# A change to a kernel

A Trainium2 kernel in Tile for eight cores. Each change is traced through the code before it is run; then its result is given, and at the end why.

## The inputs

From the reference program:

~~~python
kernel_name = 'mk_adj_preln_d1_adj_768_a9e594'
def setup_float32(seed: int = 0):
    np.random.seed(seed)
    _w = jnp.asarray
    def _rec_inputs():
        import jax
        import jax.numpy as jnp
        _gk = jax.random.key(0)
        x = -0.0004039 + 1 * jax.random.normal(jax.random.fold_in(_gk, 1), (128, 64, 768), jnp.float32)
        _a = jax.random.bernoulli(jax.random.fold_in(_gk, 2), 0.0625, (128, 64, 64))
        _a = jnp.logical_or(_a, jnp.swapaxes(_a, -1, -2))
        _a = jnp.logical_or(_a, jnp.eye(64, dtype=bool))
        _af = _a.astype(jnp.float32)
        adj = _af
        return x, adj
    x, adj = _rec_inputs()
    def _L0_gnn_setup():
        import jax, jax.numpy as jnp
        import numpy as np
        B, S, H, L = (32, 512, 768, 2)
        def _layer_norm(z, a, b, eps=0.001):
            mu = jnp.mean(z, axis=-1, keepdims=True)
            sigma = jnp.std(z, axis=-1, keepdims=True, ddof=1)
            return (z - mu) / (sigma + eps) * a + b
        key = jax.random.key(0)
        ks = jax.random.split(key, 6)
        hidden_state = jax.random.normal(ks[0], (B, S, H), dtype=jnp.float32)
        adjacency_matrix = (jax.random.uniform(ks[1], (B, S, S)) < 0.2).astype(jnp.float32)
        W_left = 0.05 * jax.random.normal(ks[2], (L, H, H), dtype=jnp.float32)
        W_right = 0.05 * jax.random.normal(ks[3], (L, H, H), dtype=jnp.float32)
        W_lin = 0.05 * jax.random.normal(ks[4], (L, H, H), dtype=jnp.float32)
        b_lin = jnp.zeros((L, H), dtype=jnp.float32)
        ln_a = jnp.ones((L, H), dtype=jnp.float32)
        ln_b = jnp.zeros((L, H), dtype=jnp.float32)
        return {'hidden_state': hidden_state, 'adjacency_matrix': adjacency_matrix, 'W_left': W_left, 'W_right': W_right, 'W_lin': W_lin, 'b_lin': b_lin, 'ln_a': ln_a, 'ln_b': ln_b}
    _L0_gnn_all = _L0_gnn_setup()
    _L0_gnn_in = {k: v for k, v in _L0_gnn_all.items() if k in ('W_left', 'W_right', 'W_lin', 'b_lin', 'ln_a', 'ln_b', )}
    del _L0_gnn_all
    return {
        "x": x,
        "adj": adj,
        "L0_gnn_W_left": _L0_gnn_in["W_left"],
        "L0_gnn_W_right": _L0_gnn_in["W_right"],
        "L0_gnn_W_lin": _L0_gnn_in["W_lin"],
        "L0_gnn_b_lin": _L0_gnn_in["b_lin"],
        "L0_gnn_ln_a": _L0_gnn_in["ln_a"],
        "L0_gnn_ln_b": _L0_gnn_in["ln_b"],
    }
def setup_inputs():
    return {k: jnp.asarray(v).astype(jnp.bfloat16) for k, v in setup_float32(0).items()}
~~~

## The kernel

This version passes the check below.

~~~python
import math
from contextlib import ExitStack
from concourse import bass, mybir
from concourse.libnrt import (
    PhysicalAddress,
    get_dma_mask_from_physical,
    logical_to_physical_core_id,
)
from concourse.masks import make_identity
BF = mybir.dt.bfloat16
F32 = mybir.dt.float32
ACT = mybir.ActivationFunctionType
ALU = mybir.AluOpType
P = 128
D = 768
KC = 6
S = 64
NT = 8
VIA_DRAM = {0, 1, 2, 3}
SPLIT_FROM = 5
N_WARM = 9
def input_shard_spec():
    s = ("core_a", "core_b", "hbm")
    return {"x": (s, None, None), "adj": (s, None, None)}
def kernel(tc, ins, outs):
    nc = tc.nc
    x = ins["x"][:, :, :].rearrange("b s d -> (b s) d").rearrange("(t p) d -> p t d", p=P)
    adj = ins["adj"]
    wl_d, wr_d, wn_d = (ins["L0_gnn_" + k] for k in ("W_left", "W_right", "W_lin"))
    b_d, a_d, lb_d = (ins["L0_gnn_" + k] for k in ("b_lin", "ln_a", "ln_b"))
    out_v = (
        outs[0][:, :, :]
        .rearrange("b s d -> (b s) d")
        .rearrange("(r t p) d -> p r t d", r=8, p=P)
    )
    temper = 1.0 / math.sqrt(D)
    with (
        tc.sbuf_pool(name="const", bufs=1) as cp,
        tc.sbuf_pool(name="work", bufs=2) as wp,
        tc.psum_pool(name="pbig", bufs=4) as pbig,
        tc.psum_pool(name="pq", bufs=3) as pq,
        tc.psum_pool(name="pu", bufs=1) as pu,
        tc.tile_pool(name="dram", bufs=1, space=bass.MemoryType.DRAM) as dp,
    ):
        warm = cp.tile([P, 2], F32, name="warm")
        nc.vector.memset(warm[:], 0.0)
        nc.scalar.activation(warm[:], warm[:], ACT.Exp)
        ident = cp.tile([P, P], BF, name="ident")
        make_identity(nc, ident[:])
        dummy = cp.tile([P, 512], BF, name="dummy")
        nc.vector.memset(dummy[:], 0.0)
        half = cp.tile([P, 1], F32, name="half")
        nhalf = cp.tile([P, 1], F32, name="nhalf")
        nc.gpsimd.memset(half[:], 0.5)
        nc.gpsimd.memset(nhalf[:], -0.5)
        xt = cp.tile([P, NT, D], BF, name="xt")
        wq = [cp.tile([P, 2, KC, D], BF, name=f"wq{l}") for l in range(2)]
        wt = [cp.tile([P, KC, D], BF, name=f"wt{l}") for l in range(2)]
        ws = [cp.tile([P, 2, 4, 3, 384], BF, name=f"ws{l}") for l in range(2)]
        def load_w(dst, src):
            nc.sync.dma_start(out=dst, in_=src.rearrange("(c p) h -> p c h", p=P))
        def load_wt(l):
            nc.sync.dma_start_transpose(out=wt[l][:], in_=wn_d[l])
        adj_t = cp.tile([P, 4, P], BF, name="adj_t")
        adj_n = cp.tile([P, NT, S], BF, name="adj_n")
        lnrow = cp.tile([2 * KC, P], BF, name="lnrow")
        bias_bc = cp.tile([P, 2, D], BF, name="bias_bc")
        a1_bc = cp.tile([P, D], BF, name="a1_bc")
        b1_bc = cp.tile([P, D], BF, name="b1_bc")
        def bcast(ap):
            return ap.unsqueeze(0).to_broadcast([P, D])
        for t in range(2):
            nc.sync.dma_start(out=xt[:, t, :], in_=x[:, t, :])
        load_w(wq[0][:, 0, :, :384], wl_d[0][:, :384])
        load_w(wq[0][:, 0, :, 384:], wl_d[0][:, 384:])
        load_w(wq[0][:, 1], wr_d[0])
        nc.sync.dma_start(out=xt[:, 2:4, :], in_=x[:, 2:4, :])
        adj_r = adj[:, :, :].rearrange("(a m) i j -> a i m j", a=2)
        adj_nr = adj[:, :, :].rearrange("(t a) j i -> a j t i", a=2)
        load_wt(0)
        for a in range(2):
            nc.sync.dma_start(
                out=adj_t[a * S : (a + 1) * S].rearrange("i g (b j) -> i (g b) j", b=2),
                in_=adj_r[a],
            )
        for a in range(2):
            nc.sync.dma_start(out=adj_n[a * S : (a + 1) * S], in_=adj_nr[a])
        nc.sync.dma_start(out=xt[:, 4:, :], in_=x[:, 4:, :])
        def first_stats(ts):
            res = []
            for t in ts:
                mv = wp.tile([P, 2], F32, name="mv0", bufs=4)
                st = wp.tile([P, 2, 6], F32, name="st0")
                for j in range(2):
                    nc.vector.bn_stats(st[:, j, :], xt[:, t, j * 384 : (j + 1) * 384])
                nc.vector.bn_aggr(mv[:], st[:])
                rs = wp.tile([P, 1], F32, name="rs0", bufs=4)
                nc.vector.tensor_scalar_add(rs[:], mv[:, 1:2], 1e-5)
                nc.gpsimd.tensor_tensor(rs[:], rs[:], nhalf[:], op=ALU.pow)
                res.append((t, mv, rs))
            return res
        def first_shift(stats):
            res = []
            for t, mv, rs in stats:
                nm = wp.tile([P, 1], F32, name="nm0", bufs=4)
                nc.vector.scalar_tensor_tensor(
                    nm[:], mv[:, 0:1], -1.0, rs[:], op0=ALU.mult, op1=ALU.mult
                )
                res.append((t, rs, nm))
            return res
        def first_relu(t, rs, nm):
            h = wp.tile([P, D], BF, name="h0", bufs=2)
            nc.scalar.activation(h[:], xt[:, t, :], ACT.Relu, bias=nm[:], scale=rs[:])
            return h
        def head_norms():
            mv = [wp.tile([P, 2], F32, name="mv0", bufs=4) for _ in range(2)]
            st = [wp.tile([P, 2, 6], F32, name="st0") for _ in range(2)]
            rs = [wp.tile([P, 1], F32, name="rs0", bufs=4) for _ in range(2)]
            h = [wp.tile([P, D], BF, name="h0", bufs=2) for _ in range(2)]
            dg = [wp.tile([P, P], BF, name="dg", bufs=2) for _ in range(2)]
            def bn(t, j):
                nc.vector.bn_stats(st[t][:, j, :], xt[:, t, j * 384 : (j + 1) * 384])
            def center(t):
                nc.vector.bn_aggr(mv[t][:], st[t][:])
                nc.vector.tensor_scalar_add(rs[t][:], mv[t][:, 1:2], 1e-5)
                nc.gpsimd.tensor_tensor(rs[t][:], rs[t][:], nhalf[:], op=ALU.pow)
                nc.vector.tensor_scalar(
                    h[t][:], xt[:, t, :], mv[t][:, 0:1], 0.0, op0=ALU.subtract, op1=ALU.max
                )
            def diag(t):
                nc.vector.tensor_scalar_mul(dg[t][:], ident[:], rs[t][:])
            bn(0, 0)
            bn(0, 1)
            center(0)
            bn(1, 0)
            diag(0)
            bn(1, 1)
            yield h[0], dg[0]
            center(1)
            diag(1)
            yield h[1], dg[1]
        def head_flip(h, dg, hT, pool, name):
            for i in range(3):
                c0 = 2 * i
                pt = pool.tile([P, 512], F32, name=name)
                for c in range(2):
                    nc.tensor.matmul(
                        pt[:, c * P : (c + 1) * P],
                        h[:, (c0 + c) * P : (c0 + c + 1) * P],
                        dg[:],
                        start=True,
                        stop=True,
                    )
                dst = hT[:, c0 : c0 + 2]
                src = pt[:, :256].rearrange("p (c t) -> p c t", c=2)
                if i == 1:
                    nc.vector.tensor_copy(dst, src)
                else:
                    nc.scalar.copy(dst, src)
        def dma_flip(h, hT):
            nc.sync.dma_start_transpose(out=hT, in_=h[:])
        adjT = cp.tile([P, NT, S], BF, name="adjT")
        mask = cp.tile([P, NT, 2, S], BF, name="mask")
        lnT = cp.tile([P, 2 * KC], F32, name="lnT")
        def masks():
            pt = pq.tile([P, 512], F32, name="q")[:].bitcast(BF)
            for g in range(4):
                nc.tensor.transpose(pt[:, g * P : (g + 1) * P], adj_t[:, g, :], ident[:])
            ln = pt[:, 4 * P : 4 * P + 2 * KC]
            nc.tensor.transpose(ln, lnrow[:], ident[: 2 * KC, : 2 * KC])
            nc.vector.tensor_copy(
                adjT[:].rearrange("p (a g) i -> p g a i", a=2),
                pt[:, : 4 * P].rearrange("p (g a i) -> p g a i", g=4, a=2),
            )
            nc.vector.tensor_copy(lnT[:], ln)
            for b in range(2):
                r = slice(b * S, (b + 1) * S)
                nc.gpsimd.affine_select(
                    out=mask[r, :, 1, :], in_=adjT[r], pattern=[[0, NT], [-1, S]],
                    compare_op=ALU.is_ge, fill=0.0, base=0, channel_multiplier=1,
                )
                nc.gpsimd.affine_select(
                    out=mask[r, :, 0, :], in_=adj_n[r], pattern=[[0, NT], [1, S]],
                    compare_op=ALU.is_gt, fill=0.0, base=0, channel_multiplier=-1,
                )
        cnt = {"hl": 0, "et": 0}
        def q_part(l, hT, ps, b, sides):
            v = ps[:].rearrange("p (m a s i) -> p m a s i", m=2, a=2, s=2)
            for s in sides:
                for m in range(2):
                    c = (2 * b + m) * P
                    for k in range(KC):
                        nc.tensor.matmul(
                            v[:, m, :, s, :],
                            wq[l][:, 1 - s, k, c : c + P],
                            hT[:, k, :].rearrange("p (a i) -> p a i", a=2),
                            start=k == 0,
                            stop=k == KC - 1,
                        )
        def q_evac(q, ps, b, dve=False):
            dst = q[:, b * 512 : (b + 1) * 512]
            if dve:
                nc.vector.tensor_copy(dst, ps[:])
            else:
                nc.scalar.copy(dst, ps[:])
        def q_bank(l, hT, q, b, dve=False):
            ps = pq.tile([P, 512], F32, name="q")
            q_part(l, hT, ps, b, (1, 0))
            q_evac(q, ps, b, dve)
        def weight_sum(l, w, i, k, eng):
            def blk(o, c):
                return wq[l][:, w, 3 * c + k, o * 384 : (o + 1) * 384]
            d = ws[l][:, w, :, k, :]
            a, b, op = (
                (blk(1, 0), blk(1, 1), ALU.add),
                (d[:, 0], blk(0, 0), ALU.subtract),
                (blk(0, 0), blk(1, 0), ALU.subtract),
                (blk(0, 1), d[:, 1], ALU.subtract),
            )[i]
            eng.tensor_tensor(d[:, i], a, b, op=op)
        def weight_sum_all(l, w, i, eng):
            v = wq[l][:, w].rearrange("p (c k) (o x) -> p o c k x", c=2, o=2)
            d = ws[l][:, w]
            a, b, op = (
                (v[:, 1, 0], v[:, 1, 1], ALU.add),
                (d[:, 0], v[:, 0, 0], ALU.subtract),
                (v[:, 0, 0], v[:, 1, 0], ALU.subtract),
                (v[:, 0, 1], d[:, 1], ALU.subtract),
            )[i]
            eng.tensor_tensor(d[:, i], a, b, op=op)
        def token_sums(hs, eng):
            tt = wp.tile([P, 4, 3, P], BF, name="tt", bufs=2)
            lo = [h[:, 0:3, :] for h in hs]
            hi = [h[:, 3:6, :] for h in hs]
            eng.tensor_tensor(tt[:, 0], lo[1], lo[0], op=ALU.subtract)
            eng.tensor_tensor(tt[:, 1], hi[1], tt[:, 0], op=ALU.subtract)
            eng.tensor_tensor(tt[:, 3], hi[0], tt[:, 1], op=ALU.subtract)
            eng.tensor_tensor(tt[:, 2], hi[1], lo[1], op=ALU.subtract)
            return tt
        class Wino:
            def __init__(self, l, w, hs, tt, qs, pool, name):
                self.l, self.w, self.hs, self.tt, self.qs = l, w, hs, tt, qs
                self.x, self.y, self.v = (
                    pool.tile([P, 512], F32, name=name)[:, :384] for _ in range(3)
                )
            def a(self, o, c):
                return wq[self.l][:, self.w, 3 * c : 3 * c + 3, o * 384 : (o + 1) * 384]
            def s(self, i):
                return ws[self.l][:, self.w, i]
            def b(self, c, t):
                return self.hs[t][:, 3 * c : 3 * c + 3, :]
            def mm(self, dst, a, b, first=True):
                for m in range(3):
                    for k in range(3):
                        nc.tensor.matmul(
                            dst[:, m * P : (m + 1) * P],
                            a[:, k, m * P : (m + 1) * P],
                            b[:, k, :],
                            start=first and m == 0 and k == 0,
                            stop=m == 2 and k == 2,
                            skip_group_check=not first,
                        )
            def put(self, o, t, a, b):
                dst = self.qs[t][:].rearrange("p (c a s i) -> p c a s i", c=KC, a=2, s=2)
                shape = dict(m=3, a=2)
                nc.vector.tensor_tensor(
                    dst[:, 3 * o : 3 * o + 3, :, 1 - self.w, :],
                    a.rearrange("p (m a i) -> p m a i", **shape),
                    b.rearrange("p (m a i) -> p m a i", **shape),
                    op=ALU.add,
                )
            def keep(self):
                kept = wp.tile([P, 384], F32, name="kept", bufs=4)
                nc.scalar.copy(kept[:], self.x)
                return kept[:]
            def p1(self):
                self.mm(self.x, self.a(0, 0), self.b(0, 0))
                self.u1 = self.keep()
            def p2(self):
                self.mm(self.y, self.a(0, 1), self.b(1, 0))
            def put11(self):
                self.put(0, 0, self.u1, self.y)
            def p4(self):
                self.mm(self.v, self.a(1, 1), self.tt[:, 3])
            def p6(self):
                self.mm(self.x, self.s(1), self.tt[:, 1], False)
            def keep2(self):
                self.u2 = self.keep()
            def p5(self):
                self.mm(self.y, self.s(0), self.tt[:, 0])
            def p7(self):
                self.mm(self.x, self.s(2), self.tt[:, 2], False)
                self.u3 = self.keep()
            def put2(self):
                self.put(1, 1, self.u3, self.y)
                self.put(1, 0, self.u3, self.v)
            def p3(self):
                self.mm(self.y, self.s(3), self.b(1, 1), False)
                self.put(0, 1, self.u2, self.y)
        def hlin_mm(l, hT, j, ks=range(KC), ps=None):
            if ps is None:
                ps = pbig.tile([P, 512], F32, name="big")
            for k in ks:
                nc.tensor.matmul(
                    ps[:, :384],
                    hT[:, k, :],
                    wt[l][:, k, j * 384 : (j + 1) * 384],
                    start=k == 0,
                    stop=k == KC - 1,
                )
            return ps
        def hlin_add(l, ps, ht, j):
            r = slice(j * 384, (j + 1) * 384)
            nc.vector.tensor_tensor(ht[:, r], ps[:, :384], bias_bc[:, l, r], op=ALU.add)
        def hlin_half(l, hT, ht, j):
            hlin_add(l, hlin_mm(l, hT, j), ht, j)
        def hlin_new():
            ht = hlins[cnt["hl"] % 4]
            cnt["hl"] += 1
            return ht
        def hlin_of(l, hT):
            ht = hlin_new()
            for j in range(2):
                hlin_half(l, hT, ht, j)
            return ht
        def u_of(ts, hTs, qs):
            for i in range(len(ts)):
                qv = qs[i][:].rearrange("p (k a c) -> p k a c", k=KC, a=2)
                for k in range(KC - 1, -1, -1):
                    for a in range(2):
                        for h in range(2):
                            r = slice(a * S + h * 32, a * S + h * 32 + 32)
                            c = slice(h * 32, h * 32 + 96)
                            nc.tensor.matmul(
                                up[r, i, c],
                                hTs[i][:, k, r],
                                qv[:, k, a, c],
                                start=k == KC - 1,
                                stop=k == 0,
                            )
            return up[:].rearrange("p t (s i) -> p t s i", s=2)
        def softmax_of(ts, up, between=None):
            e = exp_of(ts, up)
            if between:
                between()
            return weights_of(ts, e)
        def exp_of(ts, up):
            return exp_act(ts, exp_in(ts, up))
        def exp_in(ts, up):
            n = len(ts)
            um = wp.tile([P, 2, 2, S], F32, name="um")
            nc.vector.tensor_tensor(
                um[:, :n], up[:, :n], mask[:, ts[0] : ts[0] + n], op=ALU.mult
            )
            us = wp.tile([P, 2, S], F32, name="us")
            nc.vector.tensor_tensor(us[:, :n], um[:, :n, 0, :], um[:, :n, 1, :], op=ALU.add)
            return us
        def exp_act(ts, us):
            n = len(ts)
            e = wp.tile([P, 2, S], BF, name="e")
            nc.scalar.activation(e[:, :n], us[:, :n], ACT.Exp, scale=temper)
            return e
        def weights_of(ts, e):
            res = []
            for i in range(len(ts)):
                et = ets[cnt["et"] % NE]
                cnt["et"] += 1
                for a in range(2):
                    r = slice(a * S, (a + 1) * S)
                    nc.vector.tensor_tensor(
                        et[r, a * S : (a + 1) * S], e[r, i], adjT[r, ts[i]], op=ALU.mult
                    )
                res.append(et)
            return res
        def ctx_stats(et, hl):
            st = wp.tile([P, 2, 6], F32, name="st")
            mv = wp.tile([P, 2], F32, name="mv", bufs=4)
            sm = wp.tile([P, 1], F32, name="sm", bufs=4)
            sg = wp.tile([P, 1], F32, name="sg", bufs=4)
            pss = [None, None]
            for j in (1, 0):
                pss[j] = pbig.tile([P, 512], F32, name="big")
                nc.tensor.matmul(
                    pss[j][:, : 384 + j],
                    et[:],
                    hl[:, j * 384 : (j + 1) * 384 + j],
                    start=True,
                    stop=True,
                )
                nc.vector.bn_stats(st[:, j, :], pss[j][:, :384])
            nc.vector.bn_aggr(mv[:], st[:])
            nc.gpsimd.tensor_tensor(sg[:], mv[:, 1:2], half[:], op=ALU.pow)
            nc.vector.tensor_scalar(
                sm[:], pss[1][:, 384:385], 1e-10, 1e-3, op0=ALU.add, op1=ALU.mult
            )
            return pss, mv, sm, sg
        def ctx_scale(stt):
            pss, mv, sm, sg = stt
            nc.vector.scalar_tensor_tensor(
                sm[:], sg[:], math.sqrt(D / (D - 1)), sm[:], op0=ALU.mult, op1=ALU.add
            )
            rs = wp.tile([P, 1], F32, name="rs", bufs=4)
            nc.vector.reciprocal(rs[:], sm[:])
            return rs
        def ctx_shift(stt, rs):
            nm = wp.tile([P, 1], F32, name="nm", bufs=4)
            nc.vector.scalar_tensor_tensor(
                nm[:], stt[1][:, 0:1], -1.0, rs[:], op0=ALU.mult, op1=ALU.mult
            )
            return nm
        def ctx_scale_shift(stt):
            rs = ctx_scale(stt)
            return rs, ctx_shift(stt, rs)
        def ctx_norm(stt, rs, nm):
            nt = wp.tile([P, D], BF, name="n", bufs=4)
            for j in range(2):
                nc.scalar.activation(
                    nt[:, j * 384 : (j + 1) * 384], stt[0][j][:, :384], ACT.Identity,
                    bias=nm[:], scale=rs[:],
                )
            return nt
        def relu_ln(raw, hT2):
            for k in range(KC):
                nc.scalar.activation(
                    hT2[:, k, :], raw[:, k, :], ACT.Relu,
                    bias=lnT[:, KC + k : KC + k + 1], scale=lnT[:, k : k + 1],
                )
        def final_mul(nt):
            nc.vector.tensor_tensor(nt[:], nt[:], a1_bc[:], op=ALU.mult)
        def final_bias(nt, eng=nc.vector):
            eng.tensor_tensor(nt[:], nt[:], b1_bc[:], op=ALU.add)
        def final_add(t, nt):
            o = cp.tile([P, D], BF, name=f"o{t}")
            nc.vector.scalar_tensor_tensor(
                o[:], nt[:], 0.0, xt[:, t, :], op0=ALU.max, op1=ALU.add
            )
            return o[:]
        def final(t, nt):
            final_mul(nt)
            final_bias(nt)
            return final_add(t, nt)
        def fast_scale(stt, halves=(0, 1)):
            pss, mv = stt[0], stt[1]
            t1 = wp.tile([P, D], F32, name="fa", bufs=1)
            for j in halves:
                r = slice(j * 384, (j + 1) * 384)
                nc.vector.scalar_tensor_tensor(
                    t1[:, r], pss[j][:, :384], mv[:, 0:1], a1_bc[:, r],
                    op0=ALU.subtract, op1=ALU.mult,
                )
            return t1, ctx_scale(stt)
        def fast_out(t, t1, rs, c0, w):
            r = slice(c0, c0 + w)
            t2 = wp.tile([P, w], BF, name=f"fb{w}", bufs=2)
            o = cp.tile([P, w], BF, name=f"o{t}_{c0}")
            nc.vector.scalar_tensor_tensor(
                t2[:], t1[:, r], rs[:], b1_bc[:, r], op0=ALU.mult, op1=ALU.add
            )
            nc.vector.scalar_tensor_tensor(
                o[:], t2[:], 0.0, xt[:, t, r], op0=ALU.max, op1=ALU.add
            )
            return o[:]
        hT1 = [wp.tile([P, KC, 2 * P], BF, name="hT", bufs=6) for _ in range(4)]
        hT2 = [None] * 4
        def view(hTs, t):
            return hTs[t // 2][:, :, (t % 2) * P : (t % 2 + 1) * P]
        PIECES = [(t, 0, D) for t in range(NT - 1)] + [(NT - 1, 0, 384), (NT - 1, 384, 384)]
        rooms = [
            [wq[0][:].rearrange("p a k d -> p (a k d)"), 0],
            [ws[0][:].rearrange("p a i k d -> p (a i k d)"), 0],
            [wt[0][:].rearrange("p k d -> p (k d)"), 0],
        ]
        parts = []
        n_sems = 0
        for i, (t, _, w) in enumerate(PIECES):
            split = [(1, 3), (4, 4)] if t >= SPLIT_FROM else [(1, 7)]
            row = []
            for r0, nr in split:
                if t in VIA_DRAM:
                    slots = dp.tile([nr, P, w], BF, name=f"recv{i}_{r0}")[:]
                else:
                    for room in rooms:
                        if room[1] + nr * w <= room[0].shape[-1]:
                            break
                    slots = room[0][:, room[1] : room[1] + nr * w]
                    slots = slots.rearrange("p (r w) -> p r w", w=w)
                    room[1] += nr * w
                row.append((r0, nr, slots, n_sems))
                n_sems += 1
            parts.append(row)
        cell = {}
        def open_exchange(stack):
            cell["cc"] = stack.enter_context(
                tc.collective(
                    replica_groups=[list(range(8))],
                    shared_outs=[part[2] for row in parts for part in row],
                    sems=n_sems,
                )
            )
        def send(t, j, o):
            cc = cell["cc"]
            p = t + j
            _, c0, w = PIECES[p]
            via = t in VIA_DRAM
            for arm in tc.SwitchCoreId([mybir.EngineType.Pool, mybir.EngineType.SP], n=256):
                rank = arm.logical % 8
                root = logical_to_physical_core_id(arm.logical - rank, arm.node_id_4)
                if rank == 0:
                    nc.sync.dma_start(out=out_v[:, 0, t, c0 : c0 + w], in_=o)
                    for r0, nr, slots, sem in parts[p]:
                        total = 0
                        for r in range(r0, r0 + nr):
                            src = logical_to_physical_core_id(arm.logical + r, arm.node_id_4)
                            total += bin(get_dma_mask_from_physical(src % 128, root)).count("1")
                        cc.wait_entry_barrier(synchronizes=[slots])
                        cc.wait_inc(cc.sems[sem], total, acquire=[slots])
                        nc.sync.dma_start(
                            out=out_v[:, r0 : r0 + nr, t, c0 : c0 + w],
                            in_=slots.rearrange("r p f -> p r f") if via else slots,
                        )
                else:
                    pa = PhysicalAddress.from_phys(root)
                    r0, _, slots, sem = [q for q in parts[p] if q[0] <= rank][-1]
                    cc.remote_dma(
                        slots[rank - r0] if via else slots[:, rank - r0, :],
                        o,
                        remote_sem=cc.sems[sem],
                        pid=pa.pnc,
                        routing_id=pa.rid,
                        dma_engine_mask=get_dma_mask_from_physical(int(arm) % 128, root),
                    )
        def new_q():
            return wp.tile([P, 2 * KC * P], BF, name="q", bufs=4)
        with tc.manual_schedule(
            engines={
                mybir.EngineType.PE,
                mybir.EngineType.Pool,
                mybir.EngineType.DVE,
                mybir.EngineType.Activation,
                mybir.EngineType.SP,
            }
        ), ExitStack() as stack:
            up = pu.tile([P, 2, 2 * S], F32, name="u")
            nc.vector.memset(up[:], 0.0)
            pw = pbig.tile([P, 512], F32, name="big")
            for _ in range(N_WARM):
                nc.tensor.matmul(pw[:], dummy[:, :P], dummy[:], start=True, stop=True)
            heads = head_norms()
            NE = 4
            ets = [cp.tile([P, P], BF, name=f"et{i}") for i in range(NE)]
            hlins = [cp.tile([P, D + 1], BF, name=f"hl{i}") for i in range(4)]
            for t in ets:
                nc.gpsimd.memset(t[:], 0.0)
            for t in hlins:
                nc.gpsimd.memset(t[:, D : D + 1], 1.0)
            prev = stats = None
            todo = [[(w, i, k) for i in (0, 1, 3, 2) for k in range(3)] for w in range(2)]
            def jobs(n, w):
                for _ in range(n):
                    if todo[w]:
                        weight_sum(1, *todo[w].pop(0), (nc.gpsimd, nc.vector)[w])
            for ui in range(6):
                l, g = divmod(ui, 4)
                ts = [2 * g, 2 * g + 1]
                hs = [view(hT1 if l == 0 else hT2, t) for t in ts]
                qs = [new_q() for _ in ts]
                steps = []
                if ui == 0:
                    first = next(heads)
                    head_flip(*first, hs[0], pq, "q")
                    banks = [pq.tile([P, 512], F32, name="q") for _ in range(3)]
                    q_part(0, hs[0], banks[0], 0, (1,))
                    second = next(heads)
                    q_part(0, hs[0], banks[1], 1, (1,))
                    head_flip(*second, hs[1], pbig, "big")
                    q_part(0, hs[0], banks[2], 2, (1,))
                    nc.gpsimd.dma_start(out=bias_bc[:, 0, :], in_=bcast(b_d[0]))
                    nc.gpsimd.dma_start(out=lnrow[0:KC], in_=a_d[0].rearrange("(c p) -> c p", p=P))
                    nc.gpsimd.dma_start(out=lnrow[KC:], in_=lb_d[0].rearrange("(c p) -> c p", p=P))
                    banks += [pbig.tile([P, 512], F32, name="big") for _ in range(3)]
                    for b in range(3):
                        q_part(0, hs[1], banks[3 + b], b, (1,))
                    for b in range(6):
                        q_part(0, hs[b // 3], banks[b], b % 3, (0,))
                        q_evac(qs[b // 3], banks[b], b % 3)
                        if b == 1:
                            fs = first_stats([2, 3])
                    for f in first_shift(fs):
                        dma_flip(first_relu(*f), view(hT1, f[0]))
                    for i in (0, 1, 2):
                        weight_sum_all(0, 0, i, nc.vector)
                elif ui < 5:
                    left = Wino(l, 0, hs, tt, qs, pq, "q")
                    left.p1()
                    left.p2()
                    left.put11()
                    if ui == 1:
                        fs = first_stats([4, 5])
                        for k in range(3):
                            weight_sum(0, 1, 2, k, nc.gpsimd)
                    left.p4()
                    if stats:
                        nts = [ctx_norm(stats[0], sc[0], sh[0])]
                        us = exp_in(prev[1], uv)
                    else:
                        prev = (*prev[:2], weights_of(prev[1], e), prev[3])
                    if ui == 2:
                        fs += first_stats([7])
                    left.p6()
                    left.p5()
                    left.keep2()
                    if stats:
                        nts.append(ctx_norm(stats[1], sc[1], sh[1]))
                        e = exp_act(prev[1], us)
                        prev = (*prev[:2], weights_of(prev[1], e), prev[3])
                    right = Wino(l, 1, hs, tt, qs, pbig, "big")
                    right.p1()
                    right.p2()
                    right.put11()
                    if ui < 3:
                        fs = first_shift(fs)
                    left.p7()
                    left.put2()
                    if ui < 3:
                        for f in fs:
                            dma_flip(first_relu(*f), view(hT1, f[0]))
                    right.p4()
                    if ui == 1:
                        weight_sum_all(0, 1, 3, nc.vector)
                    else:
                        jobs(3, 1)
                    if stats:
                        raw = wp.tile([P, KC, 2 * P], BF, name="raw", bufs=1)
                        for k in range(2):
                            dma_flip(nts[k], raw[:, :, k * P : (k + 1) * P])
                    right.p6()
                    right.keep2()
                    right.p5()
                    left.p3()
                    if ui == 1:
                        fs = first_stats([6])
                        tt = token_sums([view(hT1, 4), view(hT1, 5)], nc.gpsimd)
                    else:
                        jobs(2, 0)
                    hl0 = hlin_new()
                    ps = hlin_mm(l, hs[0], 0)
                    hlin_add(l, ps, hl0, 0)
                    if 1 < ui < 4:
                        nxt = hT1 if ui < 3 else hT2
                        g = (ui + 1) % 4
                        tt = token_sums([view(nxt, 2 * g + k) for k in range(2)], nc.gpsimd)
                    right.p7()
                    ps = hlin_mm(l, hs[0], 1, ps=pq.tile([P, 512], F32, name="q"))
                    right.put2()
                    hlin_add(l, ps, hl0, 1)
                    right.p3()
                    if ui > 1:
                        jobs(3, 1)
                    hl1 = hlin_new()
                    ps = hlin_mm(l, hs[1], 0, ps=pq.tile([P, 512], F32, name="q"))
                    hlin_add(l, ps, hl1, 0)
                    stats = [ctx_stats(*p) for p in zip(prev[2], prev[3])]
                    jobs(4 if ui == 1 else 2, 0)
                    ps = hlin_mm(l, hs[1], 1, ps=pq.tile([P, 512], F32, name="q"))
                    hlin_add(l, ps, hl1, 1)
                    hls = [hl0, hl1]
                    if ui > 1:
                        hT2[ui - 2] = wp.tile([P, KC, 2 * P], BF, name="hT", bufs=6)
                        relu_ln(raw, hT2[ui - 2])
                    uv = u_of(ts, hs, qs)
                    sc, sh = zip(*[ctx_scale_shift(x_) for x_ in stats])
                    ets_ = None
                else:
                    us = exp_in(prev[1], uv)
                    nts = [ctx_norm(stats[0], sc[0], sh[0])]
                    e = exp_act(prev[1], us)
                    prev = (*prev[:2], weights_of(prev[1], e), prev[3])
                    nts.append(ctx_norm(stats[1], sc[1], sh[1]))
                    for step in range(6):
                        q_bank(l, hs[step // 3], qs[step // 3], step % 3, False)
                        if step == 0:
                            raw = wp.tile([P, KC, 2 * P], BF, name="raw", bufs=1)
                            for k in range(2):
                                dma_flip(nts[k], raw[:, :, k * P : (k + 1) * P])
                        if step == 1:
                            stats = [ctx_stats(*p) for p in zip(prev[2], prev[3])]
                            sc, sh = zip(*[ctx_scale_shift(x_) for x_ in stats])
                        if step == 3:
                            nts = [ctx_norm(*p) for p in zip(stats, sc, sh)]
                            open_exchange(stack)
                            for k in range(2):
                                final_mul(nts[k])
                                final_bias(nts[k])
                            send(prev[1][0], 0, final_add(prev[1][0], nts[0]))
                if ui == 0:
                    load_w(wq[1][:, 0], wl_d[1])
                    load_w(wq[1][:, 1], wr_d[1])
                if ui == 1:
                    load_wt(1)
                if ui == 2:
                    nc.gpsimd.dma_start(out=bias_bc[:, 1, :], in_=bcast(b_d[1]))
                    nc.gpsimd.dma_start(out=a1_bc[:], in_=bcast(a_d[1]))
                    nc.gpsimd.dma_start(out=b1_bc[:], in_=bcast(lb_d[1]))
                if ui == 0:
                    hl0 = hlin_new()
                    for j in range(2):
                        hlin_half(0, hs[0], hl0, j)
                        if j == 0:
                            masks()
                        weight_sum_all(0, 1, j, nc.vector)
                    for k in range(3):
                        weight_sum(0, 0, 3, k, nc.gpsimd)
                    uv = u_of(ts, hs, qs)
                    us = exp_in(ts, uv)
                    hl1 = hlin_new()
                    hls = [hl0, hl1]
                    hlin_half(0, hs[1], hl1, 0)
                    tt = token_sums([view(hT1, 2), view(hT1, 3)], nc.vector)
                    hlin_half(0, hs[1], hl1, 1)
                    e = exp_act(ts, us)
                    ets_ = None
                elif ui == 5:
                    hls = [hlin_of(l, hs[0])]
                    uv = u_of(ts, hs, qs)
                    send(prev[1][1], 0, final_add(prev[1][1], nts[1]))
                    ets_ = softmax_of(ts, uv)
                    hls.append(hlin_of(l, hs[1]))
                    hT2[3] = wp.tile([P, KC, 2 * P], BF, name="hT", bufs=6)
                    relu_ln(raw, hT2[3])
                prev = (l, ts, ets_, hls)
            pend = list(zip(prev[1], prev[2], prev[3]))
            late = []
            for t in range(4, NT):
                h = view(hT2, t)
                q = new_q()
                hl = hlin_new()
                q_bank(1, h, q, 0)
                stats = [ctx_stats(et, hl_) for _, et, hl_ in pend]
                for args in late:
                    send(*args)
                late = []
                if t == NT - 1:
                    f6 = fast_scale(stats[0])
                    q_bank(1, h, q, 1)
                    send(6, 0, fast_out(6, *f6, 0, D))
                    q_bank(1, h, q, 2)
                    ps1 = hlin_mm(1, h, 1, range(3))
                    uv = u_of([t], [h], [q])
                    hlin_mm(1, h, 1, range(3, KC), ps1)
                    ps0 = hlin_mm(1, h, 0)
                    ets_ = softmax_of([t], uv, lambda: hlin_add(1, ps1, hl, 1))
                    hlin_add(1, ps0, hl, 0)
                else:
                    sc, sh = zip(*[ctx_scale_shift(x_) for x_ in stats])
                    q_bank(1, h, q, 1)
                    if len(pend) > 1:
                        nt = ctx_norm(stats[0], sc[0], sh[0])
                        q_bank(1, h, q, 2)
                    else:
                        q_bank(1, h, q, 2)
                        nt = ctx_norm(stats[0], sc[0], sh[0])
                    ps0 = hlin_mm(1, h, 0)
                    uv = u_of([t], [h], [q])
                    hlin_add(1, ps0, hl, 0)
                    def between():
                        final_mul(nt)
                        final_bias(nt)
                    ets_ = softmax_of([t], uv, between)
                    hlin_half(1, h, hl, 1)
                    send(pend[0][0], 0, final_add(pend[0][0], nt))
                    if len(pend) > 1:
                        nt = ctx_norm(stats[1], sc[1], sh[1])
                        late.append((pend[1][0], 0, final(pend[1][0], nt)))
                pend = [(t, ets_[0], hl)]
            s7 = ctx_stats(pend[0][1], pend[0][2])
            t1, rs = fast_scale(s7, (0,))
            nm = ctx_shift(s7, rs)
            n1 = wp.tile([P, 384], BF, name="n1", bufs=1)
            nc.scalar.activation(n1[:], s7[0][1][:, :384], ACT.Identity, bias=nm[:], scale=rs[:])
            send(7, 0, fast_out(7, t1, rs, 0, 384))
            r = slice(384, D)
            nc.vector.tensor_tensor(n1[:], n1[:], a1_bc[:, r], op=ALU.mult)
            nc.vector.tensor_tensor(n1[:], n1[:], b1_bc[:, r], op=ALU.add)
            o = cp.tile([P, 384], BF, name="o7_1")
            nc.vector.scalar_tensor_tensor(
                o[:], n1[:], 0.0, xt[:, 7, r], op0=ALU.max, op1=ALU.add
            )
            send(7, 1, o[:])
~~~

## The check

Each version is built for the chip and then run in the instruction-level simulator with its race detector on. The run must end, and the outputs must be finite and agree with the reference within bounds. A version can fail by a data race, a semaphore race, a deadlock, NaN or inf, wrong values, a read of memory that it has not written, or a refusal by the build. The simulator fills memory that was never written with NaN and refuses most reads of bytes that still belong to an earlier tile. Tile gives a tile its slot at its first write; tiles of one tag take their slots in the order in which the code first writes them, while other ready work may be reordered; a deadlock over slots is found when the kernel is built.

## Change 1, to the kernel above

~~~diff
--- before.py
+++ after.py
@@ -412,7 +412,7 @@
             rs = ctx_scale(stt)
             return rs, ctx_shift(stt, rs)
         def ctx_norm(stt, rs, nm):
-            nt = wp.tile([P, D], BF, name="n", bufs=4)
+            nt = wp.tile([P, D], BF, name="n", bufs=5)
             for j in range(2):
                 nc.scalar.activation(
                     nt[:, j * 384 : (j + 1) * 384], stt[0][j][:, :384], ACT.Identity,
@@ -434,6 +434,12 @@
             nc.vector.scalar_tensor_tensor(
                 o[:], nt[:], 0.0, xt[:, t, :], op0=ALU.max, op1=ALU.add
             )
+            return o[:]
+        def final_relu(nt):
+            nc.scalar.activation(nt[:], nt[:], ACT.Relu)
+        def final_sum(t, nt):
+            o = cp.tile([P, D], BF, name=f"o{t}")
+            nc.vector.tensor_tensor(o[:], nt[:], xt[:, t, :], op=ALU.add)
             return o[:]
         def final(t, nt):
             final_mul(nt)
@@ -589,7 +595,7 @@
                         dma_flip(first_relu(*f), view(hT1, f[0]))
                     for i in (0, 1, 2):
                         weight_sum_all(0, 0, i, nc.vector)
-                elif ui < 5:
+                else:
                     left = Wino(l, 0, hs, tt, qs, pq, "q")
                     left.p1()
                     left.p2()
@@ -617,6 +623,8 @@
                     right.p1()
                     right.p2()
                     right.put11()
+                    if ui == 5:
+                        open_exchange(stack)
                     if ui < 3:
                         fs = first_shift(fs)
                     left.p7()
@@ -645,7 +653,7 @@
                     hl0 = hlin_new()
                     ps = hlin_mm(l, hs[0], 0)
                     hlin_add(l, ps, hl0, 0)
-                    if 1 < ui < 4:
+                    if 1 < ui < 5:
                         nxt = hT1 if ui < 3 else hT2
                         g = (ui + 1) % 4
                         tt = token_sums([view(nxt, 2 * g + k) for k in range(2)], nc.gpsimd)
@@ -670,28 +678,6 @@
                     uv = u_of(ts, hs, qs)
                     sc, sh = zip(*[ctx_scale_shift(x_) for x_ in stats])
                     ets_ = None
-                else:
-                    us = exp_in(prev[1], uv)
-                    nts = [ctx_norm(stats[0], sc[0], sh[0])]
-                    e = exp_act(prev[1], us)
-                    prev = (*prev[:2], weights_of(prev[1], e), prev[3])
-                    nts.append(ctx_norm(stats[1], sc[1], sh[1]))
-                    for step in range(6):
-                        q_bank(l, hs[step // 3], qs[step // 3], step % 3, False)
-                        if step == 0:
-                            raw = wp.tile([P, KC, 2 * P], BF, name="raw", bufs=1)
-                            for k in range(2):
-                                dma_flip(nts[k], raw[:, :, k * P : (k + 1) * P])
-                        if step == 1:
-                            stats = [ctx_stats(*p) for p in zip(prev[2], prev[3])]
-                            sc, sh = zip(*[ctx_scale_shift(x_) for x_ in stats])
-                        if step == 3:
-                            nts = [ctx_norm(*p) for p in zip(stats, sc, sh)]
-                            open_exchange(stack)
-                            for k in range(2):
-                                final_mul(nts[k])
-                                final_bias(nts[k])
-                            send(prev[1][0], 0, final_add(prev[1][0], nts[0]))
                 if ui == 0:
                     load_w(wq[1][:, 0], wl_d[1])
                     load_w(wq[1][:, 1], wr_d[1])
@@ -719,26 +705,43 @@
                     hlin_half(0, hs[1], hl1, 1)
                     e = exp_act(ts, us)
                     ets_ = None
-                elif ui == 5:
-                    hls = [hlin_of(l, hs[0])]
-                    uv = u_of(ts, hs, qs)
-                    send(prev[1][1], 0, final_add(prev[1][1], nts[1]))
-                    ets_ = softmax_of(ts, uv)
-                    hls.append(hlin_of(l, hs[1]))
-                    hT2[3] = wp.tile([P, KC, 2 * P], BF, name="hT", bufs=6)
-                    relu_ln(raw, hT2[3])
                 prev = (l, ts, ets_, hls)
-            pend = list(zip(prev[1], prev[2], prev[3]))
-            late = []
-            for t in range(4, NT):
+            h = view(hT2, 4)
+            q = new_q()
+            hl = hlin_new()
+            q_bank(1, h, q, 0)
+            nts = [ctx_norm(stats[0], sc[0], sh[0])]
+            us = exp_in(prev[1], uv)
+            e = exp_act(prev[1], us)
+            nts.append(ctx_norm(stats[1], sc[1], sh[1]))
+            prev = (*prev[:2], weights_of(prev[1], e), prev[3])
+            final_mul(nts[0])
+            q_bank(1, h, q, 1)
+            final_bias(nts[0])
+            final_relu(nts[0])
+            stats = [ctx_stats(*p) for p in zip(prev[2], prev[3])]
+            q_bank(1, h, q, 2)
+            send(0, 0, final_sum(0, nts[0]))
+            ps0 = hlin_mm(1, h, 0, ps=pq.tile([P, 512], F32, name="q"))
+            sc, sh = zip(*[ctx_scale_shift(x_) for x_ in stats])
+            uv = u_of([4], [h], [q])
+            hlin_add(1, ps0, hl, 0)
+            nts.append(ctx_norm(stats[0], sc[0], sh[0]))
+            ets_ = softmax_of([4], uv, lambda: final_mul(nts[1]))
+            nts.append(ctx_norm(stats[1], sc[1], sh[1]))
+            ps1 = hlin_mm(1, h, 1, ps=pq.tile([P, 512], F32, name="q"))
+            hlin_add(1, ps1, hl, 1)
+            final_bias(nts[1])
+            final_relu(nts[1])
+            send(1, 0, final_sum(1, nts[1]))
+            pend = [(4, ets_[0], hl)]
+            wait = [(2, nts[2]), (3, nts[3])]
+            for t in range(5, NT):
                 h = view(hT2, t)
                 q = new_q()
                 hl = hlin_new()
                 q_bank(1, h, q, 0)
                 stats = [ctx_stats(et, hl_) for _, et, hl_ in pend]
-                for args in late:
-                    send(*args)
-                late = []
                 if t == NT - 1:
                     f6 = fast_scale(stats[0])
                     q_bank(1, h, q, 1)
@@ -751,26 +754,25 @@
                     ets_ = softmax_of([t], uv, lambda: hlin_add(1, ps1, hl, 1))
                     hlin_add(1, ps0, hl, 0)
                 else:
-                    sc, sh = zip(*[ctx_scale_shift(x_) for x_ in stats])
+                    sc1, sh1 = ctx_scale_shift(stats[0])
                     q_bank(1, h, q, 1)
-                    if len(pend) > 1:
-                        nt = ctx_norm(stats[0], sc[0], sh[0])
-                        q_bank(1, h, q, 2)
-                    else:
-                        q_bank(1, h, q, 2)
-                        nt = ctx_norm(stats[0], sc[0], sh[0])
-                    ps0 = hlin_mm(1, h, 0)
+                    t0, nt = wait.pop(0)
+                    final_mul(nt)
+                    final_bias(nt)
+                    final_relu(nt)
+                    q_bank(1, h, q, 2)
+                    wait.append((pend[0][0], ctx_norm(stats[0], sc1, sh1)))
+                    ps0 = hlin_mm(1, h, 0, ps=pq.tile([P, 512], F32, name="q"))
+                    send(t0, 0, final_sum(t0, nt))
                     uv = u_of([t], [h], [q])
                     hlin_add(1, ps0, hl, 0)
-                    def between():
-                        final_mul(nt)
-                        final_bias(nt)
-                    ets_ = softmax_of([t], uv, between)
-                    hlin_half(1, h, hl, 1)
-                    send(pend[0][0], 0, final_add(pend[0][0], nt))
-                    if len(pend) > 1:
-                        nt = ctx_norm(stats[1], sc[1], sh[1])
-                        late.append((pend[1][0], 0, final(pend[1][0], nt)))
+                    t1, nt = wait.pop(0)
+                    ets_ = softmax_of([t], uv, lambda: final_mul(nt))
+                    ps1 = hlin_mm(1, h, 1, ps=pq.tile([P, 512], F32, name="q"))
+                    hlin_add(1, ps1, hl, 1)
+                    final_bias(nt)
+                    final_relu(nt)
+                    send(t1, 0, final_sum(t1, nt))
                 pend = [(t, ets_[0], hl)]
             s7 = ctx_stats(pend[0][1], pend[0][2])
             t1, rs = fast_scale(s7, (0,))
~~~

### Trace

1. The diff, in order.
- `ctx_norm`: tag "n" goes from 4 to 5 buffers.
- New `final_relu` (ScalarE, in place) and `final_sum` (VectorE add into `o{t}`).
- The `ui < 5` branch becomes `else`, so ui=5 uses `Wino` with `ws[1]`, `tt`, pq and pbig.
- `open_exchange(stack)` moves to ui=5, after `right.put11()`.
- Token sums are also made in ui=4.
- The old ui=5 body and its epilogue go.
- A straight-line block for tile 4 is added, with sends 0 and 1. The loop starts at t=5 and a `wait` list replaces `late`. Several `hlin_mm` banks move to pq.

2. Is every operand of ui=5 written first? `divmod(5,4)` gives l=1, g=1, ts=[2,3], `hs` in hT2[1]. That tile is made in ui=3 (`hT2[ui - 2]`). In ui=4, `1 < ui < 5` holds, `nxt` is hT2 and g=(4+1)%4=1, so `tt` is built from views 2 and 3. The tag "tt" has two slots. ui=4's `Wino` objects keep the old tile while the new one takes the slot of ui=3's, whose readers precede it. The operands exist.

3. Is `ws[1]` complete? Side 0 has 12 jobs: ui=1 takes 4, ui=2 takes 2+2, ui=3 takes 2+2, total 12. Side 1: ui=2 takes 3+3, ui=3 takes 3+3, total 12. The order (0,1,3,2) puts i=0 before 1 and 1 before 3, as `d[:, 0]` and `d[:, 1]` require. In ui=5 `jobs` finds empty lists.

4. Layer state. In ui=5 `stats` comes from ui=4 and belongs to layer-0 tiles 6 and 7. Both norms are flipped into `raw`, and `relu_ln(raw, hT2[3])` writes tiles 6 and 7. `prev` enters as layer-1 tiles [0,1] with `ets_` None. Weights come from ui=4's `uv`, and `stats` becomes that of tiles 0 and 1. `u_of` then overwrites `up` for tiles 2 and 3, after the `exp_in` read. The deleted epilogue's hT2[3] assignment is therefore replaced. The tag "hT" still sees ten tiles, and hT2[3] takes the slot of hT1[1], last read in ui=1.

5. Are all eight outputs sent once? The block sends 0 and 1, `wait`=[2,3]. At t=5: pop 2, append 4, send 2, pop 3, send 3; `wait`=[4], pend=5. At t=6: pop 4, append 5, send 4, pop 5, send 5; `wait` is empty, pend=6. At t=7, 6 is sent by `fast_out`. The tail sends 7 in two halves. The lambdas run inside `softmax_of` at once, so late binding of `nt` is harmless. The `t1` from the loop is rebound before the tail uses it.

6. Slots of "n". From L0-6 on, the allocation order is L0-6, L0-7, 0, 1, 2, 3, 4, 5. With five slots, tile 3 reuses L0-6, whose readers are the flip into `raw`, far earlier. Tile 4 reuses L0-7. Tile 5 reuses tile 0's slot, whose final read precedes `send(0)`. No writer waits on a later reader.

7. PSUM under fixed engine order. At the end of ui=5, four pbig banks hold stats of tiles 0 and 1. Both norms come before the next `ctx_stats` pair, which takes all four. `q_bank` and both `hlin_mm` use pq, at most three outstanding, each evacuated by a copy or add written next or shortly after. At t=5 only two pbig banks are needed. Stats of tiles 2 and 3 were read by their norms. At t=7: two for tile 6, read by `fast_scale`, then two for `ps1` and `ps0`; these fit four. In ui=5 the right `Wino` takes three pbig after both norms, `hlin_mm` the fourth, then stats reuse them after `p3` and the add. No cycle appears.

8. ScalarE against VectorE in the new block. ScalarE: evac 0, norm 0, exp, norm 1, evac 1, relu, evac 2. VectorE: exp_in, weights, mul, bias, bn_stats, sum. Relu waits on bias, bias on mul and norm 0; sum waits on relu. PE's stats matmuls wait for weights, and weights for exp. These edges all point backwards in program order. `rs`, `nm`, `mv`, `sm`, `sg` have four slots for two pairs, and the earlier pair is read before reuse.

9. hl and et rotation. ui=4 used hl 0,1 and ui=5 uses 2,3. Tile 4 takes 0, after the ui=5 stats matmuls read it. Tile 5 takes 1 and tile 6 takes 2, after the stats for tiles 2 and 3. Column 768 remains 1.0. For ets, tiles 2 and 3 take one pair and tile 4 the other, whose readers precede it.

10. Legality. `final_relu` is SBUF to SBUF bf16 on ScalarE; `final_sum` is a two-SBUF-input add, both from partition 0. The value is max(n,0)+x, as before.

11. Space. Constants: warm/half/nhalf 96, ident 256, dummy 1024, xt 12288, wq 36864, wt 18432, ws 36864, adj tiles and lnrow 2304, broadcasts 6144, adjT/mask/lnT 3136, ets 1024, hlins 6272, outputs 12288: 136992 B. Work: small norm tiles 512, h0 and dg 3584, tt 6144, kept 6144, um/us/e 3584, st/mv/sm/sg/rs/nm 768, n 7680, fa 3072, fb 4608, hT 18432, raw 3072, q 12288, n1 768: 70656 B. Total 207648 B against about 212,800 B; it fits by about 5,200 B.

12. Does the earlier exchange expose live weights? Receive rooms are `wq[0]`, `ws[0]`, `wt[0]`. Their readers are in ui 0 to 3; ui=5 reads index 1 only. `shared_outs` ties the opening to earlier accesses, and sends wait for the entry barrier.

13. The opening now precedes the two `dma_flip` calls into `raw`. The Trainium skill's page on debugging hangs warns that crossbar transposes together with remote writes sent and received can hang DMA. Data sends still come after these flips on each core, and the layer above serialises transposes against remote sends. A peer's first data write could arrive at rank 0 during its flips only if the peer is well ahead; rank 0 itself sends no data, only barrier signals. How the build treats a transpose inside an open collective is not printed, so a small risk remains. On SP, no flip is issued after the first receive wait, so rank 0 does not stall its own inputs.

14. Accuracy: tiles 2 and 3 of layer 1 now use the bf16 sum scheme already used for layer-1 tiles 0 and 1. The error is of the same size and a residual is added.

15. Forecast: pass. The riskiest new access is the remote write into layer-0 weight storage from an exchange opened earlier. It is closed by the last `wq[0]`, `ws[0]`, `wt[0]` reads in ui=3 and by the entry barrier, for which the sends wait. The remaining doubt is the flips inside the open exchange.

Verdict before the run: it passes the check (chance of passing: 80 in 100).

### Result

The version failed with a data race.

~~~text
   bass_rust.RaceCondition: Serialization hazard on a cycle of cores: each core sends the next a remote DMA, all can be in flight at once, and on each core one crossbar transpose can be in flight together with the DMA that arrives and the one it sends.
   core 0 > core 1: I-1901 (complete once core 1's semaphore $255 >= 16); core 1's transpose I-1927 (complete once core 1's semaphore $122 >= 64)
   core 1 > core 0: I-1901 (complete once core 0's semaphore $255 >= 14); core 0's transpose I-1927 (complete once core 0's semaphore $122 >= 64)
~~~

## Trying a fix

Step 13 found the place: ui=5 opens the exchange before both `dma_flip` calls into `raw`. I-1901, likely a ready signal, counts as a remote write each way between cores 0 and 1, beside flip I-1927 on each. The opening must follow the last flips, which moving it there supplies.

~~~diff
--- before.py
+++ after.py
@@ -624,6 +624,4 @@
                     right.p2()
                     right.put11()
-                    if ui == 5:
-                        open_exchange(stack)
                     if ui < 3:
                         fs = first_shift(fs)
@@ -642,4 +640,6 @@
                         for k in range(2):
                             dma_flip(nts[k], raw[:, :, k * P : (k + 1) * P])
+                    if ui == 5:
+                        open_exchange(stack)
                     right.p6()
                     right.keep2()
~~~

These two flips are the kernel's last transposes. With the opening written after them, as in the passing kernel, each core's signals should wait for its own transposes, so no core holds an open transpose beside a signal it sends. Pool may wait there for the flips, which need only earlier norms and the free `raw` slot, so no deadlock cycle appears. No tile or byte is added. A fault hidden in the new tile-4 block is the remaining risk. Chance of passing: 87 in 100.

The patched version passed the check.

The pass confirms that an opening below the last two flips removes the reported cycle, so the patch cures the fault; the patched version was not run on a chip. It gives up only the stretch between `right.put11()` and the flips. The opening could also stand later, anywhere above `send(0, 0, ...)`. The pass does not show what holds the signals back until the flips have completed, whether Pool waits as the forecast supposes or something else.

## Why change 1 failed

The Trainium skill's page on debugging hangs decides: remote writes, "whether they carry data or only raise a semaphore", must not close a cycle of cores with a transpose in flight on each. Before the change the opening stood at `step == 3`, below the flips of `step == 0`. The page measured a hard DMA hang on trn2 with remote DMAs; its working model counts semaphore-only writes, so a chip could hang.

The trace in hindsight. Step 13 found the right place and cited the right page, but then said "rank 0 itself sends no data, only barrier signals" as if signals were harmless. The cited page counts a semaphore-only remote write. The step also relied on transposes being serialised against remote sends. It weighed only data from a peer well ahead and never drew the two-core cycle of signals. Every `send` stands below the flips in the code, and the rank 0 arm has no `cc.remote_dma`, so data could not have closed this cycle. The patched version keeps everything else that the step examined.

Step 12 holds, but it does not bear on transposes. Step 4 says that the tag "hT" sees ten tiles, which is false: four come from `hT1` and four from `hT2`, eight in all. Its conclusion that hT2[3] takes the slot of hT1[1] still holds, since the eighth tile of six slots lands on the second. Step 11 leaves about 5,200 B to spare, near the limit; the build got as far as the race check, so space was not what failed.

To carry over. When a change moves the opening of a collective, list the crossbar transposes that can still be in flight on each core once it has opened, and count the entry signals as remote writes that can close a cycle of cores even where no data is sent.
